# A change to a kernel

A Trainium2 kernel in Tile. Each change is traced through the code before it is run; then its result is given, and at the end why.

## The inputs

From the reference program:

~~~python
kernel_name = 'mk_seq_preln_d2_jaxref_r8_545c63'
~~~

The reference program's inputs, by name, type and shape:

~~~text
L0_attn_h_t: float32 [2, 1024, 128]
L0_attn_W_DQ: float32 [128, 32]
L0_attn_b_DQ: float32 [32]
L0_attn_W_UQ: float32 [32, 1024]
L0_attn_b_UQ: float32 [1024]
L0_attn_W_DKV: float32 [128, 32]
L0_attn_b_DKV: float32 [32]
L0_attn_W_UK: float32 [32, 1024]
L0_attn_b_UK: float32 [1024]
L0_attn_W_UV: float32 [32, 1024]
L0_attn_b_UV: float32 [1024]
L0_attn_W_QR: float32 [32, 256]
L0_attn_b_QR: float32 [256]
L0_attn_W_KR: float32 [128, 32]
L0_attn_b_KR: float32 [32]
L0_attn_W_O: float32 [1024, 128]
L0_attn_b_O: float32 [128]
L0_ffn_gate_w: float32 [8, 128]
L0_ffn_expert_gate: float32 [8, 352, 128]
L0_ffn_expert_up: float32 [8, 352, 128]
L0_ffn_expert_down: float32 [8, 128, 352]
L0_ffn_shared_gate: float32 [352, 128]
L0_ffn_shared_up: float32 [352, 128]
L0_ffn_shared_down: float32 [128, 352]
L1_attn_w_qkv: float32 [128, 384]
L1_attn_w_out: float32 [128, 128]
L1_ffn_Wr: float32 [128, 8]
L1_ffn_br: float32 [8]
L1_ffn_W1: float32 [8, 128, 128]
L1_ffn_b1: float32 [8, 128]
L1_ffn_W2: float32 [8, 128, 128]
L1_ffn_b2: float32 [8, 128]
~~~

## The kernel

This version passes the check below. Parts that the changes do not touch are left out, as marked.

~~~python
import math
from contextlib import ExitStack
from itertools import chain, islice, zip_longest
import ml_dtypes
import numpy as np
import concourse.bass as bass
import concourse.tile as tile
from concourse import mybir
from concourse.masks import make_identity
from concourse._compat import with_exitstack
F32 = mybir.dt.float32
BF16 = mybir.dt.bfloat16
I32 = mybir.dt.int32
AF = mybir.ActivationFunctionType
ALU = mybir.AluOpType
AX = mybir.AxisListType
PSUM = bass.MemoryType.PSUM
P = 128
B, S, D = 2, 1024, 128
NT = S // P
NTT = B * NT
NE = 8
LN_EPS = 1e-5
H0, DC, DR = 8, 32, 32
DA = DC + 1
QSCALE = 1.0 / math.sqrt(128 + DR)
FF = 352
FCH = ((0, 128), (128, 128), (256, 96))
WE = 2 * FF + 3 * D
NBLK = (2 * S + NE * (P - 1)) // P
H1, DH, NG = 16, 8, 4
SCALE1 = DH ** -0.5
MASKED = -(2.0 ** 100)
IN_ORDER = {mybir.EngineType.PE, mybir.EngineType.DVE, mybir.EngineType.Pool}
IN_ORDER.add(mybir.EngineType.SP)
ALL_IN_ORDER = IN_ORDER | {mybir.EngineType.Activation}
XB = 12
KP = 9 * DH
@with_exitstack
def two_layers(ctx: ExitStack, tc: tile.TileContext, a: dict, out: bass.AP):
    nc = tc.nc
    const = ctx.enter_context(tc.tile_pool(name="const", bufs=1))
    xt_pool = ctx.enter_context(tc.tile_pool(name="xt", bufs=2))
    small = ctx.enter_context(tc.tile_pool(name="small", bufs=3))
    ffn = ExitStack()
    w_ffn = ffn.enter_context(tc.tile_pool(name="w_ffn", bufs=1, side="right"))
    rt = ffn.enter_context(tc.tile_pool(name="rt", bufs=1, side="right"))
    x = const.tile([P, NTT, D], F32, name="x")
# ... lines 49 to 53 left out
    ident = const.tile([P, P], F32, name="ident")
    make_identity(nc, ident)
    identb = const.tile([P, P], BF16, name="identb")
    make_identity(nc, identb)
    mask_st = const.tile([P, P], BF16, name="mask_st")
# ... lines 59 to 63 left out
    mask_ts = const.tile([P, P], BF16, name="mask_ts")
# ... lines 65 to 69 left out
    mhalf = const.tile([P, NT], F32, name="mhalf")
    nc.gpsimd.memset(mhalf, -0.5)
    rev_i = const.tile([P, NE], I32, name="rev_i")
    nc.gpsimd.iota(rev_i, pattern=[[-1, NE]], base=NE, channel_multiplier=0)
    rev = const.tile([P, NE], F32, name="rev")
    nc.vector.tensor_copy(rev, rev_i)
    end_i = const.tile([P, 1], I32, name="end_i")
    nc.gpsimd.iota(end_i, pattern=[[0, 1]], base=NE * P, channel_multiplier=1)
    row_end = const.tile([P, 1], F32, name="row_end")
    nc.vector.tensor_copy(row_end, end_i)
    def load(name, shape, src):
        t = const.tile(shape, F32, name=name)
        nc.scalar.dma_start(t, src)
        return t
    w_lat = load("w_lat", [P, 160], a["w_lat"])
    b_q = load("b_q", [DC, 1], a["b_q"])
# ... lines 86 to 88 left out
    def layernorm_steps(b, bank, xt, keep=None, halves=(0, 1), fine=False, pool=False):
        stats = small.tile([P, NT, 6], F32, name="stats")
        mv = small.tile([P, NT, 2], F32, name="mv")
        rows = [4 * half + i for half in halves for i in range(4)]
        for n in rows:
            nc.vector.bn_stats(stats[:, n, :], x[:, b * NT + n, :])
            nc.vector.bn_aggr(mv[:, n, :], stats[:, n, :])
            if fine and n % 2:
                yield
        rstd = small.tile([P, len(rows)], F32, name="rstd")
        inverse = rsqrt_pool if pool else rsqrt_steps
        for _ in inverse(mv[:, rows[0] : rows[-1] + 1, 1], rstd, len(rows)):
            if fine:
                yield
        xns = []
        for m, n in enumerate(rows):
            if keep is None:
                xn = small.tile([P, D], F32, name="xn", bufs=4)
            else:
                xn = keep[:, n, 0:D]
            nc.vector.tensor_scalar(
                xn, x[:, b * NT + n, :], mv[:, n, 0:1], rstd[:, m : m + 1],
                ALU.subtract, ALU.mult,
            )
            xns.append(xn)
            if fine and n % 2:
                yield
        yield
        for h in range(len(halves)):
            tp = bank()
            for i in range(4):
                nc.tensor.transpose(tp[:, i * P : (i + 1) * P], xns[4 * h + i], ident)
            nc.scalar.copy(xt[:, h * 512 : (h + 1) * 512], tp)
            if fine:
                yield
        yield
    def rsqrt_steps(v, rstd, n):
        var = small.tile([P, n], F32, name="var")
        nc.vector.tensor_scalar(var, v, LN_EPS, None, ALU.add)
        half = small.tile([P, n], I32, name="vhalf")
# ... lines 129 to 132 left out
        fix = small.tile([P, n], F32, name="fix")
        for _ in range(4):
# ... lines 135 to 138 left out
    def rsqrt_pool(v, rstd, n):
        var = small.tile([P, n], F32, name="var")
        nc.gpsimd.tensor_scalar(var, v, LN_EPS, None, ALU.add)
        nc.gpsimd.tensor_tensor(rstd, var, mhalf[:, 0:n], ALU.pow)
        fix = small.tile([P, n], F32, name="fix")
        nc.gpsimd.tensor_tensor(fix, rstd, rstd, ALU.mult)
        nc.gpsimd.tensor_tensor(fix, fix, var, ALU.mult)
        nc.gpsimd.tensor_scalar(fix, fix, -0.5, 1.5, ALU.mult, ALU.add)
        nc.gpsimd.tensor_tensor(rstd, rstd, fix, ALU.mult)
        for _ in range(2):
            yield
    def spread(steps, n):
        for _ in steps:
            for _ in range(n):
                yield
    def top2_steps(s, n, low, found):
        for k in range(2):
            top = small.tile([P, n], F32, name=f"top{k}")
            nc.vector.tensor_reduce(top, s, AX.X, ALU.max)
            hot = small.tile([P, n, NE], F32, name=f"hot{k}")
# ... lines 159 to 162 left out
            at = small.tile([P, n], F32, name=f"at{k}")
# ... lines 164 to 168 left out
            if k == 0:
                yield
                rest = small.tile([P, n, NE], F32, name="rest")
                nc.vector.scalar_tensor_tensor(rest, hot, low, s, ALU.mult, ALU.add)
                s = rest
    def top2(s, n, low):
        found = []
        for _ in top2_steps(s, n, low, found):
            pass
        return found
    def after(n, steps, every=1):
        for _ in range(n):
            yield
        yield from spread(steps, every)
    def hurry(steps, n):
        for k, _ in enumerate(steps):
            if k % n == n - 1:
                yield
    def once(f, *args):
        f(*args)
        yield
    def beside(main, extras, ends=False):
        for _ in main:
            extras = [e for e in extras if next(e, e) is not e]
        while ends and extras:
            extras = [e for e in extras if next(e, e) is not e]
        return extras
    wall = w_ffn.tile([P, NE + 1, WE], F32, name="wall")
    xn_d = [tc.dram_tile([S, D], F32, name=f"xn{b}") for b in range(B)]
    ys_d = [tc.dram_tile([NBLK * P, D], F32, name=f"ys{b}") for b in range(B)]
    quot = ExitStack()
    u_pool = quot.enter_context(tc.tile_pool(name="u", bufs=2))
    w_vo = u_pool.tile([P, 2, D], F32, name="w_vo", bufs=1)
    late = []
    tri = rt.tile([P, P], BF16, name="tri")
# ... lines 204 to 208 left out
    onesq = rt.tile([P, P], BF16, name="onesq")
    nc.vector.memset(onesq, 1.0)
    before = rt.tile([P, NE, NE], F32, name="before")
# ... lines 212 to 216 left out
    def counted(name, shape, pattern, by_partition=0):
        t = rt.tile(shape, F32, name=name)
        i = rt.tile([P, P], I32, name="counted")
        n = 1
        for k in shape[1:]:
            n *= k
        nc.gpsimd.iota(i[:, 0:n], pattern=pattern, base=0, channel_multiplier=by_partition)
        nc.vector.tensor_copy(t if len(shape) == 2 else t.rearrange("p a b -> p (a b)"), i[:, 0:n])
        return t
    thr = counted("thr", [P, NE, NT], [[0, NE], [P, NT]])
    nth = counted("nth", [P, NBLK], [[1, NBLK]])
    col = counted("col", [P, P], [[1, P]])
    ids = counted("ids", [P, 2, NT], [[0, 2], [P, NT]], 1)
    PAD = 4
    cums = [rt.tile([P, PAD + NT, NE], BF16, name=f"cum{i}") for i in range(4)]
# ... lines 232 to 234 left out
    def route(b, bank, spare):
        xn = spare().rearrange("p (n d) -> p n d", d=D)
        xt = xt_pool.tile([P, S], F32, name="xt")
        yield from layernorm_steps(b, bank, xt, xn, fine=True, pool=True)
        nc.sync.dma_start(xn_d[b].rearrange("(n p) d -> p n d", p=P), xn)
        yield
        lg = bank()[:, 0 : NT * NE].rearrange("p (n e) -> p n e", e=NE)
        for n in range(NT):
            nc.tensor.matmul(
                lg[:, n, :], xt[:, n * P : (n + 1) * P], gate_w, start=True, stop=True
            )
        yield
        top = small.tile([P, NT], F32, name="lmax")
        nc.vector.tensor_reduce(top, lg, AX.X, ALU.max)
        pr = rt.tile([P, NT, NE], F32, name="probs", bufs=2)
# ... lines 250 to 254 left out
        tot = small.tile([P, NT], F32, name="tot")
# ... lines 256 to 260 left out
        for _ in top2_steps(pr, NT, -2.0, found):
            yield
        (v1, hot1, _), (v2, hot2, _) = found
# ... lines 264 to 282 left out
        t8 = rt.tile([P, NE, NT], F32, name="t8", bufs=2)
# ... lines 284 to 286 left out
        nb = rt.tile([P, NE], F32, name="nblk", bufs=2)
# ... lines 288 to 292 left out
        first = rt.tile([P, NE], F32, name="fblk", bufs=2)
        nc.vector.tensor_reduce(first, t8, AX.X, ALU.add)
        at = rt.tile([P, NT, NE], F32, name="place", bufs=2)
# ... lines 296 to 300 left out
        pf = rt.tile([P, 2, NT], F32, name="posf", bufs=2)
# ... lines 302 to 304 left out
        pos = const.tile([P, 2, NT], I32, name=f"pos{b}")
        nc.vector.tensor_copy(pos, pf)
        yield
        nc.vector.tensor_add(tot, v1, v2)
        nc.vector.tensor_scalar(tot, tot, 1e-20, None, ALU.add)
        nc.vector.reciprocal(tot, tot)
        v = rt.tile([P, 2, NT], F32, name="v", bufs=2)
# ... lines 312 to 315 left out
        for k, (by, op) in enumerate(((P - 1, ALU.bitwise_and), (7, ALU.logical_shift_right))):
            ti = rt.tile([P, 2, NT], I32, name=f"part{k}")
            nc.vector.tensor_scalar(ti, pos, by, None, op)
            tf = rt.tile([P, 2, NT], F32, name=f"partf{k}")
            nc.vector.tensor_copy(tf, ti)
            partf.append(tf)
        bc = [P, 2 * NT, NBLK]
        rb = rt.tile([P, 2 * NT, 2, NBLK], F32, name="rb")
        def flat2(t):
            return t.rearrange("p k n -> p (k n)")
        nc.vector.tensor_tensor(
            rb[:, :, 0, :], nth.unsqueeze(1).to_broadcast(bc),
# ... lines 328 to 337 left out
        of = rt.tile([P, 2, NBLK], F32, name="of", bufs=2)
        def one_hot(k):
            oh = spare().rearrange("p (n d) -> p n d", d=P)
            nc.vector.tensor_tensor(
                oh, col.unsqueeze(1).to_broadcast([P, NT, P]),
                partf[0][:, k, :].unsqueeze(2).to_broadcast([P, NT, P]), ALU.is_equal,
            )
            return oh
        yield
        ohs = [one_hot(0)]
# ... lines 348 to 350 left out
        for k in range(2):
            pi = bank()[:, 0 : 2 * NBLK]
            for n in range(NT):
                nc.tensor.matmul(
# ... lines 355 to 359 left out
            if k == 0:
                nc.vector.tensor_copy(o2, pi)
            else:
                nc.vector.tensor_tensor(o2, o2, pi, ALU.add)
        row = rt.tile([P, NBLK], I32, name=f"row{b}")
# ... lines 365 to 367 left out
        nc.vector.tensor_tensor(first, first, nb, ALU.add)
        bc = [P, NBLK, NE]
        gone = rt.tile(bc, F32, name="gone")
        nc.vector.tensor_tensor(
            gone, nth.unsqueeze(2).to_broadcast(bc), first.unsqueeze(1).to_broadcast(bc), ALU.is_ge
        )
        ef = rt.tile([P, NBLK], F32, name="ef", bufs=2)
        nc.vector.tensor_reduce(ef, gone, AX.X, ALU.add)
        nc.vector.tensor_scalar(ef, ef, float(NE - 1), float(WE), ALU.min, ALU.mult)
        base = rt.tile([P, NBLK], I32, name=f"base{b}")
        nc.vector.tensor_scalar(base, ef, float(WE), None, ALU.add)
        routed[b] = xt, pos, base, row, of[:, 1, :]
        yield
    xb_pool = ffn.enter_context(tc.tile_pool(name="xb", bufs=XB, side="right"))
    xbs, turns = {}, set()
    def get(b):
        row = routed[b][3]
        for j in range(NBLK):
            while j >= XB and (b, (j - XB) // 4) not in turns:
                yield
            xb = xb_pool.tile([P, D], F32, name="xb")
            nc.gpsimd.indirect_dma_start(
                out=xb, out_offset=None, in_=xn_d[b],
                in_offset=bass.IndirectOffsetOnAxis(ap=row[:, j : j + 1], axis=0),
                bounds_check=S - 1, oob_is_err=True,
            )
            xbs[b, j] = xb
            yield
    with ExitStack() as att:
        ps = att.enter_context(tc.tile_pool(name="ps", bufs=3, space=PSUM))
        pn = att.enter_context(tc.tile_pool(name="pn", bufs=1, space=PSUM))
        pu = att.enter_context(tc.tile_pool(name="pu", bufs=1, space=PSUM))
        wa = att.enter_context(tc.tile_pool(name="wa", bufs=1))
        lat = att.enter_context(tc.tile_pool(name="lat", bufs=2))
        q_pool = att.enter_context(tc.tile_pool(name="q", bufs=6))
        e0_pool = att.enter_context(tc.tile_pool(name="e0", bufs=10))
        s_pool = att.enter_context(tc.tile_pool(name="s", bufs=4))
        def bank0():
            return ps.tile([P, 512], F32, tag="ps", name="bank0")
        def spare0():
            t = e0_pool.tile([P, 2, 512], F32, tag="ex0", name="spare")
            return t.rearrange("p a b -> p (a b)")
        quot_bank = [lambda: pn.tile([P, 512], F32, tag="pn", name="y")]
        w_up = q_pool.tile([P, 3, H0, DA], F32, tag="q2", name="w_up")
        nc.scalar.dma_start(w_up, a["w_up"])
        w_o = q_pool.tile([P, H0, D], F32, tag="q2", name="w_o")
        nc.scalar.dma_start(w_o, a["w_o"].rearrange("(h d) e -> d h e", d=P))
        g = wa.tile([DA, H0, DC + DR], F32, name="g")
# ... lines 416 to 427 left out
        gc = wa.tile([DA, H0], F32, name="gc")
        gp = ps.tile([P, H0, DA], F32, tag="ps", name="gp")
# ... lines 430 to 435 left out
        vo = ps.tile([P, 2, D], F32, tag="ps", name="vo")
# ... lines 437 to 444 left out
        bv = q_pool.tile([P, H0, P], F32, tag="q2", name="bv")
        nc.vector.tensor_copy(bv, w_up[:, 2, :, DC : DC + 1].to_broadcast([P, H0, P]))
        bo = ps.tile([P, D], F32, tag="ps", name="bo")
# ... lines 448 to 451 left out
        b_all = wa.tile([P, D], F32, name="b_all")
        nc.vector.tensor_tensor(b_all, bo, b_o, ALU.add)
        onesb = wa.tile([P, P], BF16, name="onesb")
        nc.vector.memset(onesb, 1.0)
        ones32 = wa.tile([P, DC], F32, name="ones32")
        nc.vector.memset(ones32, 1.0)
        mps = [wa.tile([P, 4, 4, 64], BF16, name=f"mp{i}") for i in range(2)]
        for t in mps:
            nc.gpsimd.memset(t, 0.0)
        mrs = [wa.tile([P, 2, S], BF16, name=f"mr{i}") for i in range(2)]
        ctx_b, qs, last_rows = {}, {}, {}
        def prepare(b):
            xt = xt_pool.tile([P, S], F32, name="xt")
            xn = e0_pool.tile([P, NT, D], F32, tag="ex0", name="xn0")
            yield from layernorm_steps(b, bank0, xt, xn)
            cq = lat.tile([DA, S], F32, name="cq")
            nc.gpsimd.memset(cq[DC:DA, :], 1.0)
            key2 = lat.tile([P, S], F32, name="key2")
            pq = ps.tile([P, S], F32, tag="ps", name="pcq")
            pk = ps.tile([P, S], F32, tag="ps", name="pk")
            for i in range(2):
                cols = slice(512 * i, 512 * (i + 1))
                nc.tensor.matmul(
                    pq[:DC, cols], w_lat[:, 0:DC], xt[:, cols], start=True, stop=True
                )
            for i in range(2):
                cols = slice(512 * i, 512 * (i + 1))
                nc.tensor.matmul(
                    pk[:, cols], w_lat[:, DC:160], xt[:, cols], start=True, stop=True
                )
            nc.vector.tensor_scalar(cq[0:DC, :], pq[:DC, :], b_q, None, ALU.add)
            nc.vector.tensor_scalar(key2, pk, b_kr, None, ALU.add)
            yield
            val = lat.tile([P, NT, DC], F32, name="val")
            pv = ps.tile([P, NT, DC], F32, tag="ps", name="pv")
            for n in range(NT):
                nc.tensor.matmul(
                    pv[:, n, :], xt[:, n * P : (n + 1) * P], w_lat[:, DC : 2 * DC],
                    start=True, stop=True,
                )
# ... lines 492 to 494 left out
            cc = lat.tile([P, H0, NT], F32, name="cc")
            pc = ps.tile([P, NT, H0], F32, tag="ps", name="pc")
# ... lines 497 to 507 left out
        def queries(i):
# ... lines 509 to 511 left out
            for pr in range(2):
                pq = ps.tile([P, S], F32, tag="ps", name="pq")
# ... lines 514 to 519 left out
                q2 = q_pool.tile([P, S], F32, tag="q2", name="q2")
# ... lines 521 to 523 left out
        def maxima0(i):
            b, hg = divmod(i, 2)
            _, key2, _, cc = ctx_b[b]
            mx2 = small.tile([P, 4, NT, 2], F32, name="mx2a", bufs=2)
            rows = None
            for st in range(NT):
                for c in range(2):
                    for pr in range(2):
                        sc = ps.tile([P, 2, 512], F32, tag="ps", name="sc")
# ... lines 533 to 542 left out
                        yield
                    if rows and c:
                        rows()
                        rows = None
                if st % 4 == 3:
                    half = st // 4
                    sts = slice(4 * half, 4 * half + 4)
                    m4 = small.tile([P, 4, 4], F32, name="m4", bufs=2)
# ... lines 551 to 557 left out
                    for k in range(3):
                        nc.vector.tensor_copy(mp[:, :, :, k], m4)
                        if k < 2:
                            r = small.tile([P, 4, 4], F32, name=f"mq{k}", bufs=2)
                            nc.vector.tensor_tensor(r, m4, mp[:, :, :, k], ALU.subtract)
                            m4 = r
                    def rows(half=half, mp=mp):
                        pm = ps.tile([P, 2, 512], F32, tag="ps", name="pm")
                        for j in range(4):
                            for n in range(4):
                                nc.tensor.matmul(
                                    pm[
                                        64 * (j % 2) : 64 * (j % 2) + 64, j // 2,
                                        n * P : (n + 1) * P,
                                    ],
                                    mp[:, j, n, :], identb, start=True, stop=True,
                                )
                        nc.scalar.copy(mrs[i % 2][:, :, 512 * half : 512 * half + 512], pm)
            last_rows[i] = rows
        def attend0(i):
            b, hg = divmod(i, 2)
            _, key2, val, _ = ctx_b[b]
            mr = mrs[i % 2]
            def run():
                if late:
                    late.pop(0)()
            adder = nc.vector if i == 2 * B - 1 else nc.gpsimd
            for c in range(2):
                cols = slice(512 * c, 512 * (c + 1))
                ud = None
                sums = []
                for k in range(NT):
                    es = []
                    for pr in range(2):
                        sc = ps.tile([P, 2, 512], F32, tag="ps", name="sc")
# ... lines 593 to 604 left out
                        ex = e0_pool.tile([P, 2, 512], F32, name="ex0")
                        nc.scalar.activation(ex, sc, AF.Exp)
                        es.append(ex)
                        if k == 1:
                            t = s_pool.tile([P, 2, 512], F32, name="sum")
# ... lines 610 to 619 left out
                    if ud is None:
                        ud = pu.tile([P, 512], F32, tag="pu", name="ud")
                    def values(k=k, es=es, ud=ud):
                        for j in range(4):
                            nc.tensor.matmul(
                                ud[DC * j : DC * (j + 1), :], val[:, k, :],
                                es[j // 2][:, j % 2, :], start=(k == 0), stop=(k == NT - 1),
                            )
# ... lines 628 to 631 left out
                def end(c=c, ud=ud, sums=sums, es=es, values=values):
                    values()
                    us = u_pool.tile([P, 2, 512], F32, name="us", bufs=1)
                    nc.scalar.copy(us[:, 0, :], ud)
                    den = pn.tile([P, 512], F32, tag="pn", name="den")
# ... lines 637 to 643 left out
                    ot = u_pool.tile([P, 512], F32, name="ot0", bufs=1)
                    def divide(n):
                        cs = slice(n * P, (n + 1) * P)
                        rden = u_pool.tile([P, P], F32, name="rden")
                        nc.vector.reciprocal(rden, us[:, 1, cs])
                        nc.vector.tensor_tensor(ot[:, cs], us[:, 0, cs], rden, ALU.mult)
                    def add():
                        y = quot_bank[0]().rearrange("p (n d) -> p n d", d=D)
                        for n in range(4):
                            nc.tensor.matmul(
                                y[:, n, :], ot[:, n * P : (n + 1) * P], w_vo[:, hg, :],
                                start=True, stop=True,
                            )
                        n0 = b * NT + 4 * c
                        nc.vector.tensor_add(
                            x[:, n0 : n0 + 4, :], y, x[:, n0 : n0 + 4, :]
                        )
                    for n in range(4):
# ... lines 662 to 667 left out
        for _ in prepare(0):
            pass
        for _ in queries(0):
            pass
        n = 2 * B
        for i in range(n + 1):
# ... lines 674 to 678 left out
            if i == n:
                ahead = chain(hurry(route(0, bank0, spare0), 2), get(0))
            def more():
                if i == 1:
                    yield from prepare(1)
                if i + 1 < n:
                    yield from queries(i + 1)
            passes.append(spread(more(), 4))
            if i < n:
                with tc.manual_schedule(engines={mybir.EngineType.PE}):
                    for _ in zip_longest(*passes):
                        pass
            else:
                with tc.manual_schedule(engines=IN_ORDER):
                    for _ in zip_longest(*passes):
                        next(ahead, None)
    ma = ctx.enter_context(tc.tile_pool(name="ma", bufs=2, space=PSUM, reuse_waits="tile"))
    sa = ctx.enter_context(tc.tile_pool(name="sa", bufs=3, space=PSUM, reuse_waits="tile"))
    pu1 = ctx.enter_context(tc.tile_pool(name="pu1", bufs=1, space=PSUM, reuse_waits="tile"))
    def banks():
        return ma.tile([P, 2, 512], F32, tag="ma", name="banks")
    def bank1():
        return sa.tile([P, 512], F32, tag="sa", name="bank1")
    hid = ffn.enter_context(tc.tile_pool(name="hid", bufs=2, side="right", reuse_waits="tile"))
    sgp = ffn.enter_context(tc.tile_pool(name="sg", bufs=2, side="right", reuse_waits="tile"))
    blk = ffn.enter_context(tc.tile_pool(name="blk", bufs=2, side="right", reuse_waits="tile"))
    hds = [blk.tile([P, 3 * D], F32, name=f"hds{i}", bufs=1) for i in range(3)]
    for t in hds:
        nc.gpsimd.memset(t[:, FF:], 0.0)
    def shared(b):
        xt = routed[b][0]
        for gi in range(2):
            cols = slice(512 * gi, 512 * (gi + 1))
            n0 = b * NT + 4 * gi
            hd = hid.tile([P, 3, 512], F32, name="hd")
            for c, (f0, fn) in enumerate(FCH):
                gu = ma.tile([P, 2, 512], F32, tag="ma", name="gu")
                for s in range(2):
                    nc.tensor.matmul(
                        gu[:fn, s, :], wall[:, 0, FF * s + f0 : FF * s + f0 + fn],
                        xt[:, cols], start=True, stop=True,
                    )
                sl = sgp.tile([P, 512], F32, name="sl")
                nc.scalar.activation(sl[:fn], gu[:fn, 0, :], AF.Silu)
                nc.vector.tensor_mul(hd[:fn, c, :], sl[:fn], gu[:fn, 1, :])
                yield
            yield
            acc = bank1().rearrange("p (n d) -> p n d", d=D)
            for i in range(4):
                for c, (f0, fn) in enumerate(FCH):
                    c0 = 2 * FF + D * c
                    nc.tensor.matmul(
                        acc[:, i, :], hd[:fn, c, i * P : (i + 1) * P],
                        wall[:fn, 0, c0 : c0 + D], start=(c == 0), stop=(c == 2),
                    )
            nc.vector.tensor_add(x[:, n0 : n0 + 4, :], acc, x[:, n0 : n0 + 4, :])
    flat = wall.rearrange("p e w -> p (e w)")
    def blocks(b):
        _, _, base, row, weight = routed[b]
        back = ys_d[b].rearrange("(n p) d -> p n d", p=P)
        groups = [(j, min(4, NBLK - j)) for j in range(0, NBLK, 4)]
        xbts, e0s = {}, {}
        def turn(gi):
            j, m = groups[gi]
            tp = bank1()
            for i in range(m):
                nc.tensor.transpose(tp[:, i * P : (i + 1) * P], xbs[b, j + i], ident)
            xbt = blk.tile([P, 4 * P], F32, name="xbt")
            nc.scalar.copy(xbt[:, : m * P], tp[:, : m * P])
            xbts[gi] = xbt
            turns.add((b, gi))
        def up(j):
# ... lines 751 to 756 left out
            gu = ma.tile([P, 2, 512], F32, tag="ma", name="gub")
            for s in range(2):
                nc.tensor.matmul(
                    gu[:, s, 0:FF], xbts[j // 4][:, (j % 4) * P : (j % 4 + 1) * P],
                    flat[:, bass.ds(e0 + FF * s, FF)], start=True, stop=True,
                )
            sl = sgp.tile([P, FF], F32, name="slb")
# ... lines 764 to 766 left out
        def mid(j):
            ht = bank1()[:, 0 : 3 * P].rearrange("p (c n) -> p c n", n=P)
            for c in range(3):
                nc.tensor.transpose(
                    ht[:, c, :], hds[j % 3][:, c * P : (c + 1) * P], ident
                )
            h = blk.tile([P, 3, P], F32, name="hts")
            nc.scalar.copy(h, ht)
            hts[j] = h
        ybs = {}
        def down(j):
            gi = j // 4
            if gi not in ybs:
                ybs[gi] = blk.tile([P, 4, D], F32, name="yb")
            y = pu1.tile([P, D], F32, tag="pu1", name="yblk")
            for c, (f0, fn) in enumerate(FCH):
                nc.tensor.matmul(
                    y, hts[j][:fn, c, :],
                    flat[:fn, bass.ds(e0s[j] + (2 * FF + D * c), D)],
                    start=(c == 0), stop=(c == 2),
                )
            nc.vector.tensor_scalar(
                ybs[gi][:, j % 4, :], y, weight[:, j : j + 1], None, ALU.mult
            )
            j0, m = groups[gi]
            if j == j0 + m - 1:
                nc.sync.dma_start(back[:, j0 : j0 + m], ybs[gi][:, :m])
        turn(0)
        for j in range(NBLK + 2):
            if j < NBLK:
                if j % 4 == 2 and j // 4 + 1 < len(groups):
                    turn(j // 4 + 1)
                up(j)
            if 0 <= j - 1 < NBLK:
                mid(j - 1)
            if 0 <= j - 2:
                down(j - 2)
            yield
    def combine(b, half):
        pos = routed[b][1]
        for k in range(2):
            for n in range(4 * half, 4 * half + 4):
                nc.gpsimd.indirect_dma_start(
                    out=x[:, b * NT + n, :], out_offset=None, in_=ys_d[b],
                    in_offset=bass.IndirectOffsetOnAxis(ap=pos[:, k, n : n + 1], axis=0),
                    bounds_check=NBLK * P - 1, oob_is_err=True, compute_op=ALU.add,
                )
                yield
    def quotients():
        quot_bank[0] = bank1
        while late:
            late.pop(0)()
            if len(late) % 2 == 0:
                yield
    def spare1():
        return hid.tile([P, 3, 512], F32, tag="hd", name="spare")[:, 0:2].rearrange("p a b -> p (a b)")
    def experts():
        yield from blocks(0)
        passed.append("blocks")
        yield from shared(0)
        passed.append("shared")
        yield from shared(1)
        yield from blocks(1)
    passed = []
    def rows1():
        yield from hurry(route(1, bank1, spare1), 3)
        rows = get(1)
        while "blocks" not in passed:
            next(rows, None)
            yield
        for _ in range(2):
            next(rows, None)
            yield
        for half in range(2):
            for n, _ in enumerate(combine(0, half)):
                if n % 2:
                    next(rows, None)
                yield
            passed.append(half)
        yield from rows
    main = experts()
    extras = [ahead, quotients(), after(3, rows1())]
    with tc.manual_schedule(engines=ALL_IN_ORDER):
        extras = beside(islice(main, 8), extras)
    quot.close()
    early = ctx.enter_context(tc.tile_pool(name="early", bufs=1, reuse_waits="tile"))
    rope = ctx.enter_context(tc.tile_pool(name="rope", bufs=2, reuse_waits="tile"))
    qkp = [
        [early.tile([P, 4, S], BF16, name=f"{n}p{i}") for n in ("q", "k")] for i in range(3)
    ]
    WH, HV = 32, DH + 1
    vps = [early.tile([P, NT, H1 * HV + WH], F32, name=f"vp{b}") for b in range(B)]
    for t in vps:
        nc.gpsimd.memset(t, 1.0)
    ct = early.tile([P, S], F32, name="ct")
    nc.scalar.dma_start(ct, a["cos_t"])
    st_ = early.tile([P, S], F32, name="st")
    nc.scalar.dma_start(st_, a["sin_t"])
    ones1 = early.tile([1, P], F32, name="ones1")
    nc.vector.memset(ones1, 1.0)
    parts_d = [tc.dram_tile([2, 3, P, S], BF16, name=f"parts{b}") for b in range(B)]
    firsts = {}
    def heads(b, half, xt):
        cols = slice(512 * half, 512 * (half + 1))
        yield from layernorm_steps(b, bank1, xt[:, cols], None, (half,), True, b == 1)
        if half == 0:
            first = early.tile([P, P], F32, name=f"first{b}")
            nc.vector.tensor_copy(first, xt[:, 0:1].to_broadcast([P, P]))
            firsts[b] = first
        def turned(i):
            ta = rope.tile([P, 512], F32, name="ta")
            tb = rope.tile([P, 512], F32, name="tb")
            pab = banks()
            for k, w in enumerate((w_qkv, w_rot)):
                nc.tensor.matmul(
                    pab[:, k, :], w[:, D * i : D * (i + 1)], xt[:, cols],
                    start=True, stop=True,
                )
            yield
            nc.vector.tensor_tensor(ta, pab[:, 0, :], ct[:, cols], ALU.mult)
            nc.vector.tensor_tensor(tb, pab[:, 1, :], st_[:, cols], ALU.mult)
            eng, lag = (nc.gpsimd, 2) if b else (nc.vector, 1)
            eng.tensor_tensor(ta, ta, tb, ALU.add)
            for k in range(3):
                for _ in range(lag):
                    yield
                h = rope.tile([P, 512], BF16, name=f"qk{k}")
                nc.scalar.copy(h, ta)
                nc.sync.dma_start(parts_d[b][i, k, :, cols], h)
                if b == 0 and half == 1:
                    due.append(fetch(0, [(k, i)]))
                if k < 2:
                    yield
                    eng.tensor_tensor(ta, ta, h, ALU.subtract)
            yield
        due = []
        for _ in zip_longest(turned(0), chain([0], turned(1))):
            yield
            while len(due) > 2:
                next(due.pop(0))
        for f in due:
            yield
            next(f)
        if half:
            pv = banks().rearrange("p a (n d) -> p (a n) d", d=D)
            for n in range(NT):
                nc.tensor.matmul(
                    pv[:, n, :], xt[:, n * P : (n + 1) * P], w_qkv[:, 2 * D : 3 * D],
                    start=True, stop=True,
                )
            nc.scalar.copy(
                vps[b][:, :, 0 : H1 * HV].rearrange("p n (h d) -> p n h d", d=HV)[:, :, :, 0:DH],
                pv.rearrange("p n (h d) -> p n h d", d=DH),
            )
            yield
    def wait_for(what, steps):
        while what not in passed:
            yield
        yield from steps
    def fetch(i, whats=None):
        b, gr = divmod(i, NG)
        rows = slice(4 * DH * gr, 4 * DH * (gr + 1))
        for k, what in whats or [(k, what) for k in range(3) for what in range(2)]:
            for n in range(3):
                pair = 3 * k + n if what == 0 else 3 * n + k
                nc.sync.dma_start(
                    qkp[i % 3][what][DH * pair : DH * (pair + 1)].rearrange("d j s -> d (j s)"),
                    parts_d[b][what, k, rows, :].rearrange("(d j) s -> d (j s)", j=4),
                )
            yield
    def halves(i):
        return (1, 0) if i < B * NG - 1 else (0, 1)
    def maxima(i):
        qp, kp = qkp[i % 3]
        mx = small.tile([P, 4, NT], F32, name="mx")
        mx2 = small.tile([P, 4, NT // 2, 2], F32, name="mx2")
        ready = []
        def tile_of(st, c, heads):
            s0 = st * P
# ... lines 946 to 950 left out
            for n, j in enumerate(heads):
                diag = c1 == s0 + P
                nc.tensor.matmul(
                    sc[:, n, 0:w], qp[0:KP, j, s0 : s0 + P], kp[0:KP, j, c0:c1],
                    start=True, stop=not diag,
                )
                if diag:
# ... lines 958 to 960 left out
            hs = slice(heads[0], heads[-1] + 1)
            to = mx[:, hs, st] if st < NT // 2 else mx2[:, hs, st - NT // 2, c]
            nc.vector.tensor_reduce(to, sc[:, :, 0:w], AX.X, ALU.max, negate=True)
        def send(half, mp):
            tp = sa.tile([48, P], BF16, tag="sa", name="tp_m")
            nc.tensor.transpose(tp, mp.rearrange("p k j n -> p (k j n)"), identb)
            mt = small.tile([48, P], BF16, name="mt")
# ... lines 968 to 976 left out
        def take():
            if ready and ready[0][0] == 0:
                ready.pop()[1]()
            elif ready:
                ready[0][0] -= 1
        for half in halves(i):
            for st in range(4 * half + 3, 4 * half - 1, -1):
                for c in range(half + 1):
                    w = min(st * P + P - 512 * c, 512)
                    for heads in ((0, 1, 2, 3),) if w <= 256 else ((0, 1), (2, 3)):
                        tile_of(st, c, heads)
                        take()
# ... lines 989 to 991 left out
            if half:
                nc.vector.tensor_tensor(m4, mx2[:, :, :, 0], mx2[:, :, :, 1], ALU.min)
            mp = small.tile([P, 3, 4, 4], BF16, name="mp")
            rest = m4
            for k in range(3):
                if k < 2:
                    nc.gpsimd.tensor_copy(mp[:, k], rest)
                    r = small.tile([P, 4, 4], F32, name=f"mr{k}") if k == 0 else mp[:, 2]
                    nc.gpsimd.tensor_tensor(r, rest, mp[:, k], ALU.subtract)
                    rest = r
            ready.append([1, lambda half=half, mp=mp: send(half, mp)])
            yield
        late.append(ready.pop()[1])
    def both_heads(b, xt):
        halves = [heads(b, half, xt) for half in range(2)]
        ready = [2 * b + half for half in range(2)]
        return [wait_for(n, after(6 if b == 0 else 3, h)) for n, h in zip(ready, halves)]
    def heads0():
        xt = xt_pool.tile([P, S], F32, name="xt")
        for _ in hurry(zip_longest(*both_heads(0, xt)), 2):
            yield
        yield
        passed.append("fetched")
        yield from after(4, fetch(1))
    def results1():
        for half in range(2):
            yield from spread(combine(1, half), 2)
            passed.append(2 + half)
    def heads1():
        xt = xt_pool.tile([P, S], F32, name="xt")
        for _ in zip_longest(*both_heads(1, xt)):
            yield
    late = []
    first_maxima = wait_for("fetched", maxima(0))
    with tc.manual_schedule(engines=ALL_IN_ORDER):
        for _, kp in qkp:
            nc.sync.dma_start(kp[KP : KP + 3].rearrange("k j s -> k (j s)"), a["ones"])
        extras += [heads0(), first_maxima]
        extras = beside(main, extras)
        extras += [results1(), heads1()]
        while first_maxima in extras:
            extras = beside(islice([0], 1), extras)
    ffn.close()
    u1_pool = ctx.enter_context(tc.tile_pool(name="u1", bufs=6, reuse_waits="tile"))
    e_pool = ctx.enter_context(tc.tile_pool(name="e", bufs=17, reuse_waits="tile"))
    o_pool = ctx.enter_context(tc.tile_pool(name="o", bufs=2, reuse_waits="tile"))
    f_pool = ctx.enter_context(tc.tile_pool(name="f", bufs=2, reuse_waits="tile"))
    us = {}
    def attend(i):
        b, gr = divmod(i, NG)
        qp, kp = qkp[i % 3]
        us[i] = u1_pool.tile([P, S], F32, name="u1")
        up = None
        steps = [(c, k) for c in halves(i) for k in range(4 * c + 4)]
        for n, (c, k) in enumerate(steps):
            t0 = k * P
            c0, lo, hi = 512 * c, max(512 * c, t0), 512 * c + 512
            w = hi - lo
            m = 1 if w > 256 else 2
            es = []
            for j0 in range(0, 4, m):
                sc = bank1().rearrange("p (m w) -> p m w", m=m)
                for j in range(m):
                    nc.tensor.matmul(
                        sc[:, j, 0:w], kp[0 : KP + 3, j0 + j, t0 : t0 + P],
                        qp[0 : KP + 3, j0 + j, lo:hi], start=True, stop=True,
                    )
                ex = e_pool.tile([P, 512], F32, name="ex").rearrange("p (m w) -> p m w", m=m)
                nc.scalar.activation(ex[:, :, 0:w], sc[:, :, 0:w], AF.Exp, scale=SCALE1)
                if lo == t0:
                    on = ex[:, :, 0:P]
                    nc.gpsimd.affine_select(
                        out=on, in_=on, compare_op=ALU.is_ge, fill=0.0, base=0,
                        pattern=[[0, m], [1, P]], channel_multiplier=-1,
                    )
                es += [ex[:, j, 0:w] for j in range(m)]
                if m == 1 and j0 == 1:
                    yield
            if n % 2 == 0:
                flush()
            if k == 0:
                up = pu1.tile([P, 512], F32, tag="pu1", name="up")
            def values(c=c, k=k, lo=lo, c0=c0, es=es, up=up, end=(t0 + P == hi)):
                for j in range(4):
                    h = HV * (4 * gr + j)
                    nc.tensor.matmul(
                        up[WH * j : WH * (j + 1), lo - c0 :],
                        vps[b][:, k, h : h + WH], es[j],
                        start=(k == 0), stop=end,
                    )
                if end:
                    nc.scalar.copy(us[i][:, 512 * c : 512 * (c + 1)], up)
            late.append(values)
            yield
    def flush():
        for f in late:
            f()
        late.clear()
    chosen = {}
    def choose(b):
        pv = bank1()
        nc.tensor.matmul(
            pv[:, 0:P], w_qkv[:, 2 * D : 3 * D], firsts[b], start=True, stop=True
        )
        v0 = f_pool.tile([P, P], F32, name="v0")
        nc.vector.tensor_copy(v0, pv[:, 0:P])
        yield
        pr = bank1()
        nc.tensor.matmul(pr[:, 0:D], v0, w_out1, start=True, stop=False)
        nc.tensor.matmul(pr[:, 0:D], ones1, x[0:1, b * NT, :], start=False, stop=True)
        r0 = f_pool.tile([P, D], F32, name="r0")
        nc.vector.tensor_copy(r0, pr[:, 0:D])
        stats = f_pool.tile([P, 6], F32, name="rstats")
        mv = f_pool.tile([P, 2], F32, name="rmv")
        nc.vector.bn_stats(stats, r0)
        nc.vector.bn_aggr(mv, stats)
        rstd = f_pool.tile([P, 1], F32, name="rrstd")
        yield from rsqrt_pool(mv[:, 1:2], rstd, 1)
        nc.vector.tensor_scalar(r0, r0, mv[:, 0:1], rstd, ALU.subtract, ALU.mult)
        yield
        yield
        pt = bank1()
        nc.tensor.transpose(pt[:, 0:P], r0, ident)
        rt0 = f_pool.tile([P, P], F32, name="rt0")
        nc.vector.tensor_copy(rt0, pt[:, 0:P])
        yield
        rt = bank1()
        nc.tensor.matmul(rt[:, :NE], rt0, w_r, start=True, stop=True)
        rs = small.tile([P, 1, NE], F32, name="rs")
        nc.vector.tensor_tensor(rs[:, 0, :], rt[:, :NE], b_r, ALU.add)
        w1, w2, b1, b2 = [], [], [], []
        for k, (_, _, at) in enumerate(top2(rs, 1, -3.0e38)):
            row = f_pool.tile([P, 1], I32, name=f"row{k}")
            nc.vector.tensor_scalar(row, at, float(-P), row_end, ALU.mult, ALU.add)
            ex = f_pool.tile([P, 1], I32, name=f"exp{k}")
            nc.vector.tensor_scalar(ex, at, -1.0, float(NE), ALU.mult, ALU.add)
            for kept, name, src, idx, width, last in (
                (w1, "w1", "w1", row, D, NE * D - 1), (b1, "b1", "b1", row, 1, NE * D - 1),
                (w2, "w2", "w2", row, D, NE * D - 1), (b2, "b2", "b2", ex, D, NE - 1),
            ):
                t = f_pool.tile([P, width], F32, name=f"{name}_{k}")
                nc.gpsimd.indirect_dma_start(
                    out=t, out_offset=None, in_=a[src],
                    in_offset=bass.IndirectOffsetOnAxis(ap=idx, axis=0),
                    bounds_check=last, oob_is_err=True,
                )
                kept.append(t)
                yield
        yield
        bsum = f_pool.tile([P, D], F32, name="bsum")
        nc.gpsimd.tensor_tensor(bsum, b2[0], b2[1], ALU.add)
        nc.gpsimd.tensor_scalar(bsum, bsum, 0.5, None, ALU.mult)
        chosen[b] = (w1, w2, b1, bsum)
        yield
    def finish(b, half):
        ot = o_pool.tile([P, 512], F32, name="ot")
        for i in range(4):
            s0 = (4 * half + i) * P
            tp = bank1().rearrange("p (h d) -> p h d", d=WH)
            for gr in range(NG):
                nc.tensor.transpose(
                    tp[:, 4 * gr : 4 * gr + 4, :], us[NG * b + gr][:, s0 : s0 + P], ident
                )
            yield
            rden = small.tile([P, H1], F32, name="rden")
            nc.vector.reciprocal(rden, tp[:, :, DH])
            o = o_pool.tile([P, H1 * DH], F32, name="o")
# ... lines 1159 to 1167 left out
        py = bank1().rearrange("p (n d) -> p n d", d=D)
        for i in range(4):
            nc.tensor.matmul(
                py[:, i, :], ot[:, i * P : (i + 1) * P], w_out1, start=True, stop=True
            )
        n0 = b * NT + 4 * half
        nc.vector.tensor_add(x[:, n0 : n0 + 4, :], py, x[:, n0 : n0 + 4, :])
        yield
        xt = o_pool.tile([P, 512], F32, name="xth")
        yield from layernorm_steps(b, bank1, xt, None, (half,), True, True)
        w1, w2, b1, bsum = chosen[b]
        nc.vector.tensor_tensor(
            x[:, n0 : n0 + 4, :], x[:, n0 : n0 + 4, :],
            bsum.unsqueeze(1).to_broadcast([P, 4, D]), ALU.add,
        )
        hs = []
        for k in range(2):
            ph = bank1()
            nc.tensor.matmul(ph, w1[k], xt, start=True, stop=True)
            hk = f_pool.tile([P, 512], F32, name=f"h{k}", bufs=1)
            nc.scalar.activation(hk, ph, AF.Gelu, bias=b1[k])
            hs.append(hk)
            yield
        py = bank1().rearrange("p (n d) -> p n d", d=D)
# ... lines 1192 to 1196 left out
                )
        res = f_pool.tile([P, 4, D], F32, name="res")
        nc.vector.scalar_tensor_tensor(
            res, py, 0.5, x[:, n0 : n0 + 4, :], ALU.mult, ALU.add
        )
        nc.sync.dma_start(
            out[n0 * P : (n0 + 4) * P, :].rearrange("(n p) d -> p n d", p=P), res
        )
        yield
    n = B * NG
    for i in range(1, n + 1):
        passes = []
        if i < n:
            passes.append(maxima(i))
        passes.append(attend(i - 1))
        if i + 1 < n:
            extras.append(after(1, fetch(i + 1)))
        b, gr = divmod(i, NG)
        if gr == 1:
            extras.append(after(4, choose(b), 3))
        if gr == 0:
            first, other = halves(i - 1)
            extras.append(after(18 if first else 9, finish(b - 1, first)))
            extras.append(after(30, finish(b - 1, other)))
        with tc.manual_schedule(engines=ALL_IN_ORDER if i < 4 else IN_ORDER):
            extras = beside(zip_longest(*passes), extras)
            if i == n:
                flush()
                extras = beside((), extras, True)
def kernel(**inputs):
    import numpy as np
    import concourse.bacc as bacc
    from concourse.bass_utils import run_bass_kernel_spmd
    i = {k: np.asarray(v) for k, v in inputs.items()}
    def l0(k):
        return i["L0_attn_" + k]
    def with_bias(w):
        return np.concatenate([l0("W_" + w), l0("b_" + w)[None]], axis=0)
    def ffn(w):
        return np.concatenate([i["L0_ffn_shared_" + w][None], i["L0_ffn_expert_" + w]], axis=0)
    def by_column(w):
        return w.reshape(-1, w.shape[1] // (4 * DH), 4, DH).swapaxes(2, 3).reshape(w.shape)
    half = np.arange(0, 8, 2, dtype=np.float32) / np.float32(8)
    freqs = np.arange(S, dtype=np.float32)[:, None] * (
        np.float32(1.0) / np.power(np.float32(10000.0), half)
    )[None, :].astype(np.float32)
    arrays = {
        "h": l0("h_t").reshape(B * S, D),
        "w_lat": np.concatenate([l0("W_DQ")] + 2 * [l0("W_DKV"), l0("W_KR")], axis=1),
        "b_q": l0("b_DQ")[:, None],
        "b_kr": np.concatenate(2 * [l0("b_DKV"), l0("b_KR")])[:, None],
        "b_v": l0("b_DKV"),
        "w_up": np.stack(
            [with_bias(w).reshape(DA, H0, P).transpose(2, 1, 0) for w in ("UQ", "UK", "UV")],
            axis=1,
        ),
        "w_qr": with_bias("QR").reshape(DA, H0, DR),
# ... lines 1254 to 1259 left out
        "w_qkv": np.concatenate(
            [by_column(i["L1_attn_w_qkv"][:, : 2 * D]), i["L1_attn_w_qkv"][:, 2 * D :]], axis=1
        ),
        "w_out": i["L1_attn_w_out"],
# ... lines 1264 to 1268 left out
        "cos_t": by_column(np.tile(np.cos(freqs), (1, 2 * H1))).T,
        "sin_t": by_column(
            np.tile(np.concatenate([-np.sin(freqs), np.sin(freqs)], axis=1), (1, H1))
# ... lines 1272 to 1282 left out
    args = {
        k[3:-5]: nc.dram_tensor(k, v.shape, mybir.dt.from_np(v.dtype), kind="ExternalInput").ap()
        for k, v in arrays.items()
    }
    out = nc.dram_tensor("out_0_dram", (B * S, D), F32, kind="ExternalOutput").ap()
    with tile.TileContext(nc) as tc:
        two_layers(tc, args, out)
    r = run_bass_kernel_spmd(nc, [arrays], core_ids=[0])
    return r.results[0]["out_0_dram"].reshape(B, S, D)
~~~

## The check

Each version is built for the chip and then run in the instruction-level simulator with its race detector on. The run must end, and the outputs must be finite and agree with the reference within bounds. A version can fail by a data race, a semaphore race, a deadlock, NaN or inf, wrong values, a read of memory that it has not written, or a refusal by the build. The simulator fills memory that was never written with NaN and refuses most reads of bytes that still belong to an earlier tile. Tile gives a tile its slot at its first write; tiles of one tag take their slots in the order in which the code first writes them, while other ready work may be reordered; a deadlock over slots is found when the kernel is built. The race detector takes semaphore waits and drains, with what follows from them, as order. Queue order serves between TensorE's matmuls and transposes, except in the row-tile case below; on another engine it does not order a compute instruction's write after an earlier compute instruction's read, whatever the distance. It also counts as data races, when nothing orders them, two engines on one PSUM bank and 32-partition quadrant, reads included; two matmuls from different row tiles of one tiling mode into one bank and quadrant; and two Pool instructions in which different Q7 cores both read or both write the same 16 partitions, the cores being counted from each operand's start partition. A wait on an engine's compute instruction covers its earlier compute instructions. Most reads of SBUF or PSUM bytes last written under another tensor's name are refused, padding included.

## Change 1, to the kernel above

~~~diff
--- before.py
+++ after.py
@@ -802,14 +802,19 @@
             if 0 <= j - 2:
                 down(j - 2)
             yield
+    got = {}
     def combine(b, half):
         pos = routed[b][1]
+        got[b, half] = got_pool.tile([P, 4, D], F32, name="got")
         for k in range(2):
-            for n in range(4 * half, 4 * half + 4):
+            for n in range(4):
                 nc.gpsimd.indirect_dma_start(
-                    out=x[:, b * NT + n, :], out_offset=None, in_=ys_d[b],
-                    in_offset=bass.IndirectOffsetOnAxis(ap=pos[:, k, n : n + 1], axis=0),
-                    bounds_check=NBLK * P - 1, oob_is_err=True, compute_op=ALU.add,
+                    out=got[b, half][:, n, :], out_offset=None, in_=ys_d[b],
+                    in_offset=bass.IndirectOffsetOnAxis(
+                        ap=pos[:, k, 4 * half + n : 4 * half + n + 1], axis=0
+                    ),
+                    bounds_check=NBLK * P - 1, oob_is_err=True,
+                    compute_op=ALU.add if k else ALU.bypass,
                 )
                 yield
     def quotients():
@@ -828,20 +833,20 @@
         yield from shared(1)
         yield from blocks(1)
     passed = []
+    def wait_for(what, steps):
+        while what not in passed:
+            yield
+        yield from steps
     def rows1():
         yield from hurry(route(1, bank1, spare1), 3)
         rows = get(1)
-        while "blocks" not in passed:
-            next(rows, None)
-            yield
-        for _ in range(2):
-            next(rows, None)
-            yield
+        for _ in islice(rows, XB):
+            yield
+        yield from wait_for("blocks", after(2, ()))
         for half in range(2):
             for n, _ in enumerate(combine(0, half)):
                 if n % 2:
-                    next(rows, None)
-                yield
+                    yield
             passed.append(half)
         yield from rows
     main = experts()
@@ -850,6 +855,7 @@
         extras = beside(islice(main, 8), extras)
     quot.close()
     early = ctx.enter_context(tc.tile_pool(name="early", bufs=1, reuse_waits="tile"))
+    got_pool = ctx.enter_context(tc.tile_pool(name="got", bufs=2, reuse_waits="tile"))
     rope = ctx.enter_context(tc.tile_pool(name="rope", bufs=2, reuse_waits="tile"))
     qkp = [
         [early.tile([P, 4, S], BF16, name=f"{n}p{i}") for n in ("q", "k")] for i in range(3)
@@ -868,6 +874,11 @@
     firsts = {}
     def heads(b, half, xt):
         cols = slice(512 * half, 512 * (half + 1))
+        n0 = b * NT + 4 * half
+        nc.vector.tensor_tensor(
+            x[:, n0 : n0 + 4, :], x[:, n0 : n0 + 4, :], got[b, half], ALU.add
+        )
+        yield
         yield from layernorm_steps(b, bank1, xt[:, cols], None, (half,), True, b == 1)
         if half == 0:
             first = early.tile([P, P], F32, name=f"first{b}")
@@ -885,7 +896,7 @@
             yield
             nc.vector.tensor_tensor(ta, pab[:, 0, :], ct[:, cols], ALU.mult)
             nc.vector.tensor_tensor(tb, pab[:, 1, :], st_[:, cols], ALU.mult)
-            eng, lag = (nc.gpsimd, 2) if b else (nc.vector, 1)
+            eng, lag = (nc.gpsimd, 2) if b else (nc.vector, 2)
             eng.tensor_tensor(ta, ta, tb, ALU.add)
             for k in range(3):
                 for _ in range(lag):
@@ -919,10 +930,6 @@
                 pv.rearrange("p n (h d) -> p n h d", d=DH),
             )
             yield
-    def wait_for(what, steps):
-        while what not in passed:
-            yield
-        yield from steps
     def fetch(i, whats=None):
         b, gr = divmod(i, NG)
         rows = slice(4 * DH * gr, 4 * DH * (gr + 1))
@@ -1005,14 +1012,14 @@
     def both_heads(b, xt):
         halves = [heads(b, half, xt) for half in range(2)]
         ready = [2 * b + half for half in range(2)]
-        return [wait_for(n, after(6 if b == 0 else 3, h)) for n, h in zip(ready, halves)]
+        return [wait_for(n, after(6 if b == 0 else 4, h)) for n, h in zip(ready, halves)]
     def heads0():
         xt = xt_pool.tile([P, S], F32, name="xt")
-        for _ in hurry(zip_longest(*both_heads(0, xt)), 2):
+        for _ in hurry(zip_longest(*both_heads(0, xt)), 3):
             yield
         yield
         passed.append("fetched")
-        yield from after(4, fetch(1))
+        yield from fetch(1)
     def results1():
         for half in range(2):
             yield from spread(combine(1, half), 2)
@@ -1022,7 +1029,7 @@
         for _ in zip_longest(*both_heads(1, xt)):
             yield
     late = []
-    first_maxima = wait_for("fetched", maxima(0))
+    first_maxima = wait_for("fetched", after(4, hurry(maxima(0), 2)))
     with tc.manual_schedule(engines=ALL_IN_ORDER):
         for _, kp in qkp:
             nc.sync.dma_start(kp[KP : KP + 3].rearrange("k j s -> k (j s)"), a["ones"])
~~~

### Trace

1. Hunks in order.
 - `combine`: gathers go to a new tile `got[b, half]` of [P, 4, D] instead of `x`; k=0 uses `ALU.bypass`, k=1 `ALU.add`.
 - `wait_for` moves up. `rows1` takes 12 gathers first, waits for "blocks", then runs `combine(0, half)` at two DMAs a step.
 - `got_pool`: bufs=2, 4096 bytes per partition.
 - `heads`: adds `got[b, half]` to `x` on Vector, then yields.
 - `turned`: lag 1 becomes 2 for b=0.
 - `both_heads`: 3 becomes 4 for b=1.
 - `heads0`: hurry 2 becomes 3, and `fetch(1)` loses its `after(4, ...)`.
 - `first_maxima`: `after(4, hurry(maxima(0), 2))`.

2. Who writes `got` before the add? k=0, n=0..3 write all four [P, D] slices, and k=1 adds onto written bytes from the same Pool queue. The Trainium skill's DMA page says that an accumulating DMA must wait for the earlier DMA's semaphore; Tile tracks that write-after-write on one tile. Accumulate on GpSimd is the permitted path. Index: `pos[:, k, 4*half+n]` is the old column. Closed.

3. Are `wait_for` and `got_pool` bound when used? `rows1` runs 8 steps before `got_pool` exists, but stays behind "blocks", which needs 25 yields of `blocks(0)` (NBLK = 3064 // 128 = 23, plus 2). Bound in time.

4. Does `blocks(1)` find its `xbs`? Number the steps of `main`: `blocks(0)` is 1–25, `shared(0)` 26–33, `shared(1)` 34–41, `blocks(1)` 42–66. `rows1` starts at step 4; hidden yields of `route` are left out, but with about 38 yields in all, hurried by 3, the 12 gathers end by about step 27. `combine(0)` then runs at 30–37, so `passed.append(0)` comes at 34 and `passed.append(1)` at 38. `yield from rows` stands ready at 38, before `turn(0)` of b=1 at 42. Gathers 12..15 follow at 42–45, and `turn(3)` needs them at 52. In order.

5. Could the add in `heads(0, half)` come before the add in `shared(0)`? Both are tracked through `x`, and addition commutes. It must only precede the layernorm: the `shared(0)` adds are emitted at 30 and 34, while `heads(0,0)` starts at 36 and `heads(0,1)` at 40 (six `after` yields, three a step). The first tile reads rows 0..3, added at 30; the second reads rows 4..7, added at 34. That holds.

6. Slots of `got`: the tiles are written in order (0,0), (0,1), (1,0), (1,1). The third needs the add of `heads(0,0)`, emitted at 36, long before `results1` exists after step 66. The fourth needs the add at 40. There is no cycle over slots.

7. The new pacing shifts program order, so the DRAM handover matters: `fetch(4)` reads `parts_d[1]`, which `turned` writes in `heads(1, ·)`. Nothing makes `fetch(4)` wait in Python; it is appended at i=3 with `after(1, fetch(i + 1))`. Does `heads1` still finish first?

8. End of `heads0`: `heads(0,1)` takes 1 (add), about 11 (layernorm, taking 4 yields for the partly hidden `rsqrt_steps`), 11 (the zipped `turned`), 2 (`due`) and 1, so 26. With the six before it that is 32 zip steps from 38 at three a step, ending at 48. "fetched" comes at 49. `first_maxima` then spends 49–52 in `after(4)`.

9. Length of `maxima(0)`: the half 1 tiles are st 7: 2+2, st 6: 2+2, st 5: 2+1, st 4: 2+1, so 14; half 0 is 2+2+1+1 = 6. One yield per tile (that line lies in the omitted part) plus one per half gives at most about 22. Hurried by 2 that is 11 steps, 53–63. So `first_maxima` is exhausted near 64, while `main` lasts to 66.

10. Consequence: `while first_maxima in extras:` runs no trip. `results1()` and `heads1()` get no step before the i=1 pass. In the old version "fetched" comes near 59 and the unhurried `maxima(0)` ends near 81, so `results1` had about 15 steps there. That head start is gone.

11. Count from i=1, step 1. A pass is the longer of `maxima(i)` (22) and `attend(i-1)`. `attend` has 14 yields for c=1 (six k with two, two with one) and 6 for c=0, so 20. Hence i=1 is 1–22, i=2 is 23–44, and i=3 starts at 45.

12. `results1` is unchanged: `spread(combine(1, half), 2)` is 8 × 2 = 16 steps per half. `passed` gets 2 at step 17 and 3 at step 33. `wait_for(3, after(4, h))` spends 33–36. `heads(1,1)` adds at 37, its layernorm takes 38–46, and `turned(0)` starts at 47. With lag 2 the first `nc.sync.dma_start(parts_d[b][i, k, :, cols], h)` for columns 512..1023 comes at 50, then 53 and 56; `turned(1)` follows one step later, ending at 57.

13. `fetch(4)`: `after(1)` uses 45, and the fetches run at 46–51. Step 46 reads `parts_d[1][0, 0, rows, :]` over all 1024 columns; the upper 512 are first written at 50. Step 50 reads k=2, what=0, written at 56. SP is in `ALL_IN_ORDER` at i=3, so the program order stands, and Tile orders the late writes after these reads, not before.

14. Check of the model on the old code: 15 steps of head start plus 44 puts `fetch(4)` at about 61, and the old `heads(1,1)` writes its last part near 55. The old order holds, so the counts agree with the passing version. The new gap is 46 against 50 to 57. Only a `maxima` of 25 or more yields would close it, which 20 tiles and two half ends do not reach on one yield a tile.

15. Remaining places: `eng` for b=0 is still Vector and only yields change. `choose(1)` runs at i=5, after the add. The space growth is 4 KiB, and the total cannot be formed from the printed lines. `fetch(1)` at 49 follows all `parts_d[0]` writes, emitted by 48.

16. Weighing: the hidden yield lines leave some doubt, but the printed counts put the fetch of batch 1's first group ahead of the writes of its second-half columns. The DMA would take DRAM bytes that nothing has written, which the simulator holds as NaN. The forecast is a read of unwritten memory; NaN in the scores would be its follow-on sign.

Verdict before the run: it reads memory that it has not written, or goes out of bounds (chance of passing: 27 in 100).

### Result

The version produced NaN or inf.

~~~text
NonfiniteError: parts1_3287 has 16384 nan elements, 50%
~~~

## Trying a fix

Step 13 already found this. `parts1` is `parts_d[1]`; one 32-row `fetch(4)` read spans 32 x 1024 elements, and its unwritten columns 512..1023 are 16384, the reported 50%. Step 10 gives the trigger: hurried `first_maxima` removes `results1()`'s head start, which this repair is to guarantee.

~~~diff
--- before.py
+++ after.py
@@ -1037,5 +1037,5 @@
         extras = beside(main, extras)
         extras += [results1(), heads1()]
-        while first_maxima in extras:
+        while first_maxima in extras or 2 not in passed:
             extras = beside(islice([0], 1), extras)
     ffn.close()
~~~

The loop now lasts until `results1` has passed 2, about 17 steps. Upper-half stores of batch 1 then end near step 40 of the passes, while `fetch(4)` starts near 45, or 41 if each pass lasts only 20 steps. Pools and slot counts do not grow. The left-out yields and a hidden fault later in batch 1 remain the risks; the printed margin makes passing likely. Chance of passing: 85 in 100.

The patched version passed the check.

The run bears out the patch (not run on a chip): the NaN is gone, and by the counts the batch 1 stores now come before `fetch(4)`. The try names only the hurried `first_maxima` as the trigger. The earlier "fetched" (near step 49 instead of 59) is the other half: either one alone would leave about 7 or 8 rounds of head start, and the two together leave none. It cures the fault by giving `results1` at least the steps up to 2 in `passed`. It gives up the overlap of those steps with the pass at i=1. It relies on pacing: no flag ties `fetch(4)` to the end of `heads1`, and such a flag is the sturdier mend. The margin rests partly on left-out yields.

## Why change 1 failed

Inside `manual_schedule` the Python step order is the queue order of the engines it names, and Tile makes a read wait only for writes issued before it in the code. Before the change, by the counts, the rounds of `while first_maxima in extras:` alone kept the stores ahead of the fetch; no flag did.

A chip would be harmed (not run): the fetch is issued before the stores, so it copies whatever DRAM held.

The trace in hindsight. The trace reached the cause; the check words it as NaN in the DRAM buffer itself. Steps 10 to 13 decided it.

Recounted: 23 blocks, 25 and 8 yields of `main`, 20 score tiles, 20 yields of `attend`, 33 for `passed` 3, 9 yields of the pooled layernorm, and the bound of 25 in step 14 all hold. Step 3 has one miscount: `after(3, rows1())` spends the first three of the eight steps, so `rows1` itself runs 5 steps before `got_pool` exists, as the start at step 4 in the next point implies; nothing rests on it.

Steps 4, 8 and 9 rested on left-out yields (`route`, `rsqrt_steps`, `maxima`). The 50% and the pass of the patched version fit those guesses without proving each count.

To carry over. When a change re-paces interleaved generators, recount for each DRAM hand-over the step of the last store and of the first fetch; where no flag joins them, a shorter neighbouring generator can put the fetch first.
